# A change to a kernel

A Trainium2 kernel in raw Bass. Each change is traced through the code before it is run; then its result is given, and at the end why.

## The inputs

From the reference program:

~~~python
kernel_name = 'mk_adaln_d2_jaxref_r8_89d2e4'
~~~

The reference program's inputs, by name, type and shape:

~~~text
L0_attn_inputs: float32 [1, 2048, 128]
L0_attn_WQ: float32 [128, 128]
L0_attn_WK: float32 [128, 128]
L0_attn_WV: float32 [128, 128]
L0_ffn_Wr: float32 [128, 16]
L0_ffn_br: float32 [16]
L0_ffn_W1: float32 [16, 128, 512]
L0_ffn_b1: float32 [16, 512]
L0_ffn_W2: float32 [16, 512, 128]
L0_ffn_b2: float32 [16, 128]
L0_c: float32 [1, 128]
L0_wmod: float32 [128, 768]
L1_attn_W_qkvb: float32 [3088, 128]
L1_attn_W_o: float32 [128, 1024]
L1_attn_ln_g: float32 [128]
L1_attn_ln_b: float32 [128]
L1_ffn_gate_w: float32 [128, 16]
L1_ffn_gate_b: float32 [16]
L1_ffn_w1: float32 [16, 128, 176]
L1_ffn_b1: float32 [16, 176]
L1_ffn_w3: float32 [16, 128, 176]
L1_ffn_b3: float32 [16, 176]
L1_ffn_w2: float32 [16, 176, 128]
L1_ffn_b2: float32 [16, 128]
L1_ffn_sw1: float32 [128, 352]
L1_ffn_sb1: float32 [352]
L1_ffn_sw3: float32 [128, 352]
L1_ffn_sb3: float32 [352]
L1_ffn_sw2: float32 [352, 128]
L1_ffn_sb2: float32 [128]
L1_c: float32 [1, 128]
L1_wmod: float32 [128, 768]
~~~

## The kernel

This version passes the check below. Parts that the changes do not touch are left out, as marked.

~~~python
import functools
from contextlib import ExitStack
import concourse.bass as bass
from concourse import mybir
ALU = mybir.AluOpType
ACT = mybir.ActivationFunctionType
AX_X = mybir.AxisListType.X
F32 = mybir.dt.float32
BF16 = mybir.dt.bfloat16
I32 = mybir.dt.int32
U32 = mybir.dt.uint32
P = 128
EPS = 1e-5
def after(eng, sem, n):
    if isinstance(n, int) and n <= 0:
        return
    eng.wait_ge(sem, n)
def settle(eng, passed):
    eng.sem_inc(passed, 1)
def run_tiles(eng, n, unroll, work):
    deepest = max(lag for lag, _ in work)
    head = (-(-deepest // unroll) + 1) * unroll
    for s in range(head):
        for lag, stage in work:
            if 0 <= s - lag:
                stage(s - lag, (s - lag) % unroll, (s - lag) // unroll)
    with eng.Fori(head // unroll, n // unroll) as j:
        for u in range(unroll):
            for lag, stage in work:
                stage(unroll * j + (u - lag), (u - lag) % unroll, j + (u - lag) // unroll)
    for s in range(n, n + deepest):
        for lag, stage in work:
            if s - lag < n:
                stage(s - lag, (s - lag) % unroll, (s - lag) // unroll)
def run_unrolled(n, ring, work, steps=None):
    deepest = max(lag for lag, _ in work)
    for s in range(n + deepest if steps is None else steps):
# ... lines 38 to 43 stand in the diff
    for s in range(n + deepest):
        for lag, stage in work:
            t = s - lag
            if not 0 <= t < n:
                continue
            if stage is None:
                entries[t] = look_up(t, 1)[0]
            else:
                stage(t, t % ring, t // ring, entries[t])
def build(nc, x, WQ, WK, WV, Wr0, br0, W1, b1, W2, b2, c01, wmod0, wmod1,
          WqkvbT, WoT, ln_g, ln_b, Wr1, br1, w1, b1e, w3, b3e, w2, b2e,
          sw1, sb1, sw3, sb3, sw2, sb2, out):
    T, D = x.shape
    NT = T // P
# ... lines 58 to 66 left out
    HD = NH * DH
    BAND = 32
    WIN = P + 2 * BAND
    PADT = T + 2 * BAND
# ... lines 71 to 81 left out
    with ExitStack() as ctx:
# ... lines 83 to 86 left out
        bank = ctx.enter_context(nc.psum_tensor("bank", [P, 8, 512], F32))
        xres = sb("xres", [P, NT * D])
        hT = sb("hT", [P, PADT])
        big = sb("big", [P, 2 * E * H0])
        NW, LEAD = 8, 2
# ... lines 92 to 100 left out
        Wa = sb("Wa", [P, 3, D])
# ... lines 102 to 113 left out
        band = sb("band", [P, WIN])
        before = sb("before", [P, P], BF16)
# ... lines 116 to 125 left out
        gB = sb("gB", [P, 2, 2, D])
        gates = sb("gates", [P, NT, TOPK])
        lnG = sb("lnG", [P, 2, D])
        hblk = sb("hblk", [P, PADT // (2 * BAND)])
        hwin = sb("hwin", [P, 2, NT])
        htot = sb("htot", [P, 1])
# ... lines 132 to 140 left out
        tiles_int = sb("tiles_int", [E, 2, P], I32)
        cumt = sb("cumt", [P, 3, E])
        sl = sb("sl", [P, 3])
        sums = sb("sums", [P, 6, NH])
# ... lines 145 to 156 stand in the diff
        pr = work[:, 4996:4996 + 4 * P].rearrange("p (b n) -> p b n", b=2)
        pT = work[:, 5508:5508 + 4 * P].rearrange("p (b n) -> p b n", b=2)
        ends_of = [a.rearrange("p (t w) -> p t w", w=VW)
                   for a in (rows_all[:, 0:NT // 2 * VW], work[:, 6020:6020 + NT // 2 * VW])]
        free = ob + 12 * D
        ef = (work[:, 0:2 * HD], big[:, free:free + 2 * HD])
        rf = (work[:, 2 * HD:4 * HD], big[:, free + 2 * HD:free + 4 * HD])
        vc = work[:, 4 * HD:5 * HD]
        vT = work[:, 5 * HD:6 * HD]
        cent = sb("cent", [P, P])
        wo_sums = sb("wo_sums", [P, HD // P])
        h3T = [work[:, 6 * HD + P * b:6 * HD + P * b + P] for b in range(4)]
        yg = [big[:, ob + 2 * D * b:ob + 2 * D * (b + 1)] for b in range(4)]
# ... lines 170 to 187 left out
        ld_c1 = sem("ld_c1")
# ... lines 189 to 191 left out
        s_mod, s_mod_used, s_mod_ready = sem("mod_products"), sem("mod_used"), sem("mod_ready")
# ... lines 193 to 217 left out
        def ln_scale(dve, n, src, t, b):
            dve.wait_ge(n["rstd"], 2 * t + 2)
            dve.tensor_scalar(n["xn"][t % len(n["xn"])], src, n["mv"][:, b, 0:1], n["r"][:, b, 1:2],
                              ALU.subtract, ALU.mult).then_inc(n["normed"], 1)
# ... lines 222 to 257 left out
                "exps": sem(n + "exps"),
                "rank": sem(n + "rank"),
                "placed": sem(n + "placed"),
# ... lines 261 to 329 left out
        def of_group(part, steps):
            def stage(t, b, q):
                if b % 2:
                    part(t, b // 2, 2 * q + b // 2, steps * (2 * q + b // 2))
# ... lines 334 to 342 left out
        def pe_rank(pe, r, t, b, q):
# ... lines 344 to 348 left out
            for i in range(2):
# ... lines 350 to 354 left out
                last = pe.matmul(o, ones[:, :], macc[:, r["layer"], 1, :], start=False, stop=True)
# ... lines 356 to 416 left out
        a_st, a_mv, a_rstd, a_xT, a_h = sem("a_stats"), sem("a_moments"), sem("a_rstd"), sem("a_xT"), sem("a_h")
        a_n = sem("a_normed")
        a_kp, a_vp, a_k, a_v = sem("a_k"), sem("a_v"), sem("a_k_copied"), sem("a_v_copied")
        a_hs, a_tail = sem("a_block_sums"), sem("a_tails")
        a_w, a_wr = sem("a_outside_values"), sem("a_outside_rows")
        b_q, b_qT, b_s, b_sm = sem("b_q"), sem("b_qT"), sem("b_scores"), sem("b_masked")
        b_nm, b_p, b_pT, b_pTc = sem("b_negmax"), sem("b_exp"), sem("b_pT"), sem("b_pTc")
# ... lines 424 to 438 left out
        DS, TAILS = 9, 4 + NT // 4
# ... lines 440 to 454 left out
        def table(engine, entries, at, top):
            def look_up(t, count):
                _, values = nc.values_load_multi_w_load_instructions(
# ... lines 458 to 476 left out
        def _(sp):
# ... lines 478 to 506 left out
            for l in range(2):
# ... lines 508 to 549 left out
                def weights1(t, b, q):
# ... lines 551 to 553 left out
                    for k, (w, bias) in enumerate(((w1, b1e), (w3, b3e))):
                        sp.dma_start(w13v[:, e, k, :], w[e, :, :].rearrange("e d h -> d e h")).then_inc(ld_w1, 16)
                        sp.dma_start(bv[:, e, k, :], bias[e, :].rearrange("(a e) h -> a e h", a=1)
                                     .to_broadcast([P, 1, H1])).then_inc(ld_w1, 16)
                    sp.dma_start(w2s.rearrange("p (e c d) -> p e c d", e=E, c=2)[:, e, :, :],
                                 w2[e, :, :].rearrange("e (c p) d -> p e c d", p=K1)).then_inc(ld_w1, 16)
                    sp.dma_start(b2B[:, :].rearrange("p (e d) -> p e d", e=E)[:, e, :],
                                 b2e[e, :].rearrange("(a e) d -> a e d", a=1).to_broadcast([P, 1, D])).then_inc(ld_w1, 16)
# ... lines 562 to 587 left out
        def _(pool):
# ... lines 589 to 591 left out
            pool.memset(macc[:, :, :, :], 0.0)
            pool.memset(hT[:, 0:BAND], 0.0)
            pool.memset(hT[:, BAND + T:PADT], 0.0)
# ... lines 595 to 600 stand in the diff
            pool.memset(before[:, :], 1.0)
            pool.memset(upto[:, :], 1.0)
            pool.iota(expert_id[:, :], [[1, E]], base=0, channel_multiplier=0, allow_small_or_imprecise_dtypes=True)
# ... lines 604 to 609 left out
            pool.affine_select(out=band[:, :], in_=band[:, :], compare_op=ALU.is_ge, fill=0.0, base=0,
                               pattern=[[1, WIN]], channel_multiplier=-1)
            pool.memset(zeros[:, D:D + 1].bitcast(I32), NOWHERE)
            pool.affine_select(out=before[:, :], in_=before[:, :], compare_op=ALU.is_ge, fill=0.0, base=-1,
                               pattern=[[1, P]], channel_multiplier=-1)
            pool.affine_select(out=upto[:, :], in_=upto[:, :], compare_op=ALU.is_ge, fill=0.0, base=0,
                               pattern=[[1, E]], channel_multiplier=-1).then_inc(s_consts, 1)
            pool.wait_ge(s_consts, 2)
            pool.affine_select(out=band[:, :], in_=band[:, :], compare_op=ALU.is_ge, fill=0.0, base=2 * BAND - 1,
                               pattern=[[-1, WIN]], channel_multiplier=1).then_inc(s_consts, 1)
            def ends_ready(half):
                pool.memset(ends_of[half][0:2 * BAND, :, D:D + 1], 1.0).then_inc(a_tail, 1)
            def tails(g):
                pool.wait_ge(a_v, g + 2)
                pool.tensor_copy(ends_of[g // 2][0:2 * BAND, 4 * (g % 2):4 * (g % 2) + 4, 0:D],
                                 V[0:2 * BAND, 4 * g + 1:4 * g + 5, 0:D]).then_inc(a_tail, 1)
            pool.memset(V[:, :, D:D + 1], 1.0).then_inc(a_tail, 1)
            pool.tensor_copy(rows0[:, :, :, D:D + 1].rearrange("p t k a -> p (t k a)").bitcast(I32),
# ... lines 628 to 637 stand in the diff
                g = t // 2
                pool.wait_ge(ln2["normed"], t + 1)
                pool.wait_ge(router0["placed"], RANK * (g + 1))
                pool.wait_ge(router0["gated"], GATE * (g + 1))
                for i in range(2):
                    for k in range(TOPK):
# ... lines 644 to 651 stand in the diff
                    pool.indirect_dma_start(ys[l], bass.IndirectOffsetOnAxis(xg[b][:, D:D + 1].bitcast(I32), 0),
                                            yo[b], None,
                                            bounds_check=TOPK * T - 1, oob_is_err=False).then_inc(e_y[b], 16)
                return stage
            run_slots(pool, SLOTS, NX, [(0, scatter_results(0))])
            def add_results(t, b, q):
                pool.wait_ge(d_g[b // 2], 16 * (q + 1))
                for k in range(TOPK):
                    after(pool, d_x, 2 * t + k)
                    pool.tensor_tensor(xt(t), xt(t), yg[b][:, k * D:(k + 1) * D], ALU.add).then_inc(d_x, 1)
            def product(t, b, q):
                pool.wait_ge(d_f, 2 * t + 2)
                f = ef[b % 2]
                pool.tensor_tensor(rf[b % 2][:, 0:HD], f[:, 0:HD], f[:, HD:2 * HD], ALU.mult).then_inc(d_qk, 1)
            def residual(t, b, q):
                pool.wait_ge(ln4["normed"], t + 1)
                pool.tensor_tensor(ya[b], ln4["xn"][b], lnG[:, 0, :], ALU.mult).then_inc(d_y, 1)
                pool.wait_ge(d_y, 3 * t + 1)
                pool.tensor_tensor(ya[b], ya[b], lnG[:, 1, :], ALU.add).then_inc(d_y, 1)
                pool.wait_ge(d_y, 3 * t + 2)
                pool.tensor_tensor(xt(t), xt(t), ya[b], ALU.add).then_inc(d_y, 1)
            def double1(t, b, q):
                pool_double(pool, router1, t, b)
            def send1(i):
                def stage(t, b, q):
                    if b % 2 == 0:
                        return
                    g = t // 2
                    pool.wait_ge(router1["placed"], RANK * (g + 1))
                    pool.wait_ge(router1["doubled"], 2 * (t + i) if i else 2 * t)
                    for k in range(TOPK):
                        c = 2 * i + k
                        pool.indirect_dma_start(xs[1], bass.IndirectOffsetOnAxis(router1["at"][:, g, c:c + 1], 0),
                                                rows[:, (t - 1 + i) % NR, k, :], None).then_inc(sent1(g), 16)
# ... lines 686 to 690 left out
        def _(act):
            act.dma_start(wmod[:, 0, :], wmod0).then_inc(ld_c, 16)
            act.preload_act_table_set("natural_log_exp_and_others")
            for k, w in ((1, WK), (2, WV)):
                act.dma_start(Wa[:, k, :], w).then_inc(ld_attn, 16)
            act.wait_ge(ld_silu, 16)
            act.activation(sc[:, 0, :], cT[:, :], ACT.Exp, scale=-1.0).then_inc(s_silu_act, 1)
            act.dma_start(wmod[:, 1, :], wmod1).then_inc(ld_c1, 16)
            act.dma_start(Wa[:, 0, :], WQ).then_inc(ld_attn, 16)
# ... lines 700 to 707 left out
            def hidden(g):
                act.wait_ge(a_xT, g + 1)
                act.activation(hT[:, 512 * g + BAND:512 * (g + 1) + BAND], bank[:, g % 2, :], ACT.Identity,
# ... lines 711 to 717 stand in the diff
            hidden(0)
            deviations(2)
            hidden(1)
# ... lines 721 to 730 stand in the diff
                act.copy(qT[:, b % 2, :], bank[:, 0, 0:P]).then_inc(b_qT, 1)
            def exps(t, b, q):
                act.wait_ge(b_nm, t + 1)
                after(act, b_pT, t - 1)
                act.activation(pr[:, b % 2, 0:WIN + 1], sm[:, b % 2, 0:WIN + 1], ACT.Exp,
                               bias=st6[:, 2, b:b + 1]).then_inc(b_p, 1)
            def probs(t, b, q):
                act.wait_ge(b_pT, t + 1)
                after(act, b_o, t - 1)
                act.copy(pT[:, b % 2, :], bank[:, 3, 0:2 * P]).then_inc(b_pTc, 1)
            def modulate0(t, b, q):
                act_modulate(act, router0, t, b)
            def deviation2(t, b, q):
# ... lines 744 to 751 stand in the diff
                    after(act, e_h, l * SLOTS + t - 1)
                    act.activation(xgT[b % 2], bank[:, ends[b % 2], 0:P], ACT.Identity,
                                   bias=scale_shift[0], scale=scale_shift[1]).then_inc(e_xTc, 1)
                return stage
            def relu(t, b, q, e):
                act.wait_ge(e_h, t + 1)
                after(act, e_o, t - 1)
                for c in range(C0 // 2):
                    last = act.activation(hbT[b % 2][:, c * P:(c + 1) * P], hidden_half(b, c), ACT.Relu,
                                          bias=b1c[:, bass.ds(e * C0 + c, 1)])
                last.then_inc(e_hTc, 1)
            zero_rows(act, mybir.EngineType.Activation, 0, E // 2, E // 2)
            act.wait_ge(s_mod_ready, 5)
# ... lines 765 to 771 left out
            def negatives(k, ready, bk):
                def stage(t, b, q):
                    act.wait_ge(ready, t + 1)
                    after(act, d_sum, DS * (t - 2) + 6)
                    act.activation(rf[b % 2][:, k * HD:(k + 1) * HD], bank[:, bk:bk + 2, :].rearrange("p a n -> p (a n)"),
                                   ACT.Relu, scale=-1.0).then_inc(d_e, 1)
                return stage
            def exponentials(k):
                def stage(t, b, q):
                    act.wait_ge(d_e, 4 * t + 2 * k + 1)
                    act.activation(ef[b % 2][:, k * HD:(k + 1) * HD], rf[b % 2][:, k * HD:(k + 1) * HD], ACT.Exp,
                                   scale=-1.0).then_inc(d_e, 1)
# ... lines 784 to 791 left out
            def values_turned(t, b, q):
                after(act, d_o, t)
                for k in range(2):
                    act.wait_ge(d_vT, 2 * t + k + 1)
                    act.copy(vT[:, k * 512:(k + 1) * 512], bank[:, 4 + k, :]).then_inc(d_vTc, 1)
# ... lines 797 to 828 left out
            def ones_row(d):
                act.copy(sh_gated[d][-1][last_rows:last_rows + 1, :].rearrange("p (a n) -> p a n", n=P),
                         ones[last_rows:last_rows + 1, :].unsqueeze(1).to_broadcast([1, 512 // P, P])).then_inc(f_one, 1)
# ... lines 832 to 857 left out
            def act_turned(t, b, q, e):
                act.wait_ge(e_hT, t + 1)
                act.wait_ge(e_o, SLOTS + t - 1)
                act.copy(hbT[b % 2][0:K1, 0:2 * P], bank[0:K1, 3 + b % 2, 0:2 * P]).then_inc(e_hTc, 1)
# ... lines 862 to 864 left out
            act.activation(router1["ex"][:, :], router1["dx"][:, :], ACT.Exp).then_inc(router1["exps"], 1)
        @block.vector
        def _(dve):
            steps = [0]
            def link(ins):
                steps[0] += 1
                ins.then_inc(s_silu, 1)
                dve.wait_ge(s_silu, steps[0])
            dve.wait_ge(s_silu_act, 1)
            link(dve.tensor_scalar(sc[:, 1, :], sc[:, 0, :], 1.0, None, ALU.add))
            link(dve.reciprocal(sc[:, 2, :], sc[:, 1, :]))
            link(dve.tensor_tensor(sc[:, 3, :], sc[:, 2, :], cT[:, :], ALU.mult))
            dve.tensor_copy(siluB[:, :, :], sc[:, 3, :].unsqueeze(2).to_broadcast([P, 2, P])).then_inc(s_mod_used, 1)
# ... lines 878 to 882 left out
            def moments(g):
                dve.wait_ge(a_st, 4 * (g + 1))
                settle(dve, passed)
# ... lines 886 to 908 stand in the diff
                for t in range(4 * g, 4 * g + 4):
                    dve.tensor_scalar(xn1[:, t % 8, :], xt(t), mv1[:, t, 0:1], r1[:, 1, t:t + 1],
                                      ALU.subtract, ALU.mult).then_inc(a_n, 1)
# ... lines 912 to 915 left out
            dve.wait_ge(s_mod, 1)
            columns(0)
# ... lines 918 to 920 left out
            scaled(1)
            stats(3)
            moments(3)
# ... lines 924 to 976 stand in the diff
                dve.tensor_scalar(st6[:, 2, b:b + 1], st6[:, 0, b:b + 1], -1.0, None, ALU.mult).then_inc(b_nm, 1)
            def inverse(t, b, q):
                dve.wait_ge(b_o, t + 1)
                dve.reciprocal(st6[:, 1, b:b + 1], bank[:, 4, D:D + 1]).then_inc(b_inv, 1)
            def add_attended(t, b, q):
                dve.wait_ge(b_inv, t + 1)
                dve.scalar_tensor_tensor(xt(t), bank[:, 4, 0:D], st6[:, 1, b:b + 1], xt(t),
                                         ALU.mult, ALU.add).then_inc(b_x, 1)
            def measure2(t, b, q):
# ... lines 986 to 989 left out
            def norm2(t, b, q):
                dve.wait_ge(ln2["rstd"], 2 * t + 2)
                dve.tensor_scalar(rows0[:, t, :, 0:D], xt(t).unsqueeze(1).to_broadcast([P, TOPK, D]),
# ... lines 993 to 1003 stand in the diff
            def tiles_of_experts(l):
                step = functools.partial(table_step, l)
                dve.wait_ge(t_cnt, l + 1)
                dve.tensor_copy(counts[:, :], count_row).then_inc(t_counted, 1)
                step(1, dve.tensor_scalar(tiles_int[:, 0, :], by_row, float(P - 1), None, ALU.add))
                step(2, dve.tensor_scalar(tiles_int[:, 1, :], tiles_int[:, 0, :], 7, None, ALU.logical_shift_right))
                step(3, dve.tensor_copy(tiles_per[:, :], tiles_int[:, 1, :]))
            def places_of_slots(l):
# ... lines 1012 to 1015 left out
                step(6, dve.tensor_tensor(cumt[:, 2, :], cumt[:, 0, :], cumt[:, 1, :], ALU.mult))
# ... lines 1017 to 1029 left out
            def relu_half(t, b, q, e):
                dve.wait_ge(e_h, t + 1)
                after(dve, e_o, t - 1)
                for c in range(C0 // 2, C0):
                    last = dve.tensor_scalar(hbT[b % 2][:, c * P:(c + 1) * P], hidden_half(b, c),
                                             b1c[:, bass.ds(e * C0 + c, 1)], 0.0, ALU.add, ALU.max)
                last.then_inc(e_hb, 1)
            def biased(t, b, q, e):
                dve.wait_ge(e_h, SLOTS + t + 1)
                after(dve, e_act, t - 1)
                dve.tensor_tensor(hb[b % 2][:, 0:2 * H1], bank[:, 1 + b % 2, 0:2 * H1],
                                  bias_big[:, bass.ds(e * 2 * H1, 2 * H1)], ALU.add).then_inc(e_hb, 1)
            def result(t, b, q, e):
                dve.wait_ge(e_o, t + 1)
                after(dve, e_yo, t - 1)
                dve.tensor_tensor(yb[b % 2], bank[:, 5 + b % 2, 0:D], b2B[:, bass.ds(e * D, D)],
                                  ALU.add).then_inc(e_yb, 1)
            def gated_result(t, b, q, e):
                dve.wait_ge(e_yb, t + 1)
# ... lines 1049 to 1055 stand in the diff
            experts = table(mybir.EngineType.DVE, tbl, P, E - 1)
            run_slots(dve, SLOTS, NX, [(3, result), (0, None), (3, gated_result), (1, relu_half)], experts)
            dve.wait_ge(ld_l1, 16 * (4 + 2 * (1 + len(SC)) + len(SC) + 1))
            for k in range(2):
                link(dve.tensor_tensor(lnG[:, k, :], lnB[:, k, :], gB[:, 1, 0, :], ALU.mult))
            link(dve.tensor_scalar(cent[:, :], ident[:, :], -1.0 / D, None, ALU.add))
            link(dve.reduce_sum(wo_sums[:, :], Wo[:, :, :], AX_X))
            link(dve.scalar_tensor_tensor(Wo[:, :, :], wo_sums[:, :].unsqueeze(2).to_broadcast([P, HD // P, D]), -1.0 / D,
                                          Wo[:, :, :], ALU.mult, ALU.add))
            for c, (a, m) in enumerate(SC):
                m += c == len(SC) - 1
                link(dve.tensor_tensor(sw2s[0:m, c, :], sw2s[0:m, c, :], gB[0:m, 1, 1, :], ALU.mult))
# ... lines 1068 to 1070 left out
            def feature(k):
                def stage(t, b, q):
                    dve.wait_ge(d_e, 4 * t + 2 * k + 2)
                    dve.scalar_tensor_tensor(ef[b % 2][:, k * HD:(k + 1) * HD],
                                             bank[:, 2 * k:2 * k + 2, :].rearrange("p a n -> p (a n)"), 0.0,
                                             ef[b % 2][:, k * HD:(k + 1) * HD], ALU.max, ALU.add).then_inc(d_f, 1)
                return stage
            def feature_sums(t, b, q):
                dve.wait_ge(d_f, 2 * t + 2)
                dve.reduce_sum(qk_sums[:, :, :], ef[b % 2].rearrange("p (k h d) -> p k h d", k=2, h=NH), AX_X).then_inc(d_sum, 1)
            def sums_product(t, b, q):
                dve.wait_ge(d_sum, DS * t + 1)
                dve.tensor_tensor(sums[:, 1, :], qk_sums[:, 0, :], qk_sums[:, 1, :], ALU.mult).then_inc(d_sum, 1)
# ... lines 1084 to 1091 left out
            def sigmoid(t, b, q):
                dve.wait_ge(d_sum, DS * t + 4)
                dve.tensor_tensor(sums[:, 4, :], sums[:, 3, :], eb[:, b % 2, 2, :], ALU.mult).then_inc(d_sum, 1)
            def qk_reduced(t, b, q):
                dve.wait_ge(d_qk, t + 1)
                dve.reduce_sum(sums[:, 0, :], rf[b % 2][:, 0:HD].rearrange("p (h d) -> p h d", h=NH), AX_X).then_inc(d_sum, 1)
            def coefficient(t, b, q):
                dve.wait_ge(d_sum, DS * t + 6)
                dve.scalar_tensor_tensor(sums[:, 5, :], sums[:, 0, :], float(DH) ** -0.5, sums[:, 4, :],
                                         ALU.mult, ALU.mult).then_inc(d_sum, 1)
            def weighted(t, b, q):
# ... lines 1103 to 1106 left out
                for k in range(2):
                    n = NH // 2
                    dve.tensor_tensor(vc[:, k * 512:(k + 1) * 512].rearrange("p (h d) -> p h d", h=n),
                                      bank[:, 4 + k, :].rearrange("p (h d) -> p h d", h=n),
                                      sums[:, 5, k * n:(k + 1) * n].unsqueeze(2).to_broadcast([P, n, DH]),
                                      ALU.mult).then_inc(d_sum, 1)
# ... lines 1113 to 1125 left out
            picks, places = pick_parts(dve, router1), place_parts(dve, router1)
# ... lines 1127 to 1200 left out
            def result1(t, b, q, e):
                dve.wait_ge(e_o, SLOTS + t + 1)
                after(dve, e_yo, SLOTS + t - 1)
                dve.tensor_tensor(yb[b % 2], bank[:, 5 + b % 2, 0:D], b2B[:, bass.ds(e * D, D)],
                                  ALU.add).then_inc(e_yb, 1)
            def scaled_result1(t, b, q, e):
                dve.wait_ge(e_yb, SLOTS + t + 1)
                after(dve, e_y[b], moved(1, t))
                dve.tensor_tensor(yo[b], yb[b % 2], gB[:, 1, 1, :], ALU.mult).then_inc(e_yo, 1)
            def gated(t, b, q, e):
                dve.wait_ge(e_silu, t + 1)
                dve.tensor_tensor(act1[b % 2], act1[b % 2], hb[b % 2][:, H1:2 * H1], ALU.mult).then_inc(e_act, 1)
# ... lines 1213 to 1215 left out
            dve.wait_ge(router1["exps"], 1)
            dve.reduce_sum(router1["se"][:, 0, :], ex1, AX_X).then_inc(router1["gated"], 1)
# ... lines 1218 to 1220 left out
            dve.tensor_tensor(gates[:, :, :], top_ex, router1["se"][:, 1, :].unsqueeze(2).to_broadcast([P, NT, TOPK]),
                              ALU.mult).then_inc(router1["gated"], 1)
            dve.wait_ge(router1["gated"], 5)
            def add_result(t, k):
                y = y_all[:, (2 * t + k) * D:(2 * t + k + 1) * D]
                dve.scalar_tensor_tensor(xt(t), y, gates[:, t, k:k + 1], xt(t),
                                         ALU.mult, ALU.add).then_inc((g_first, g_x)[k], 1)
# ... lines 1228 to 1235 left out
        def _(pe):
            pe.wait_ge(s_mod_used, 1)
            pe.wait_ge(ld_c, 16)
            def mod_columns(l):
# ... lines 1240 to 1253 stand in the diff
                for i in range(4):
                    last = pe.transpose(bank[:, g % 2, i * P:(i + 1) * P], xn1[:, (4 * g + i) % 8, :], ident[:, :])
# ... lines 1256 to 1317 stand in the diff
                after(pe, b_pTc, t)
                for k in range(2):
                    last = pe.transpose(bank[:, 3, k * P:(k + 1) * P], pr[:, b % 2, k * P:(k + 1) * P], ident[:, :])
# ... lines 1321 to 1330 stand in the diff
                pe.matmul(o, pT[:, b % 2, P:2 * P], ends_of[t // (NT // 2)][:, t % (NT // 2), :],
                          start=False, stop=True).then_inc(b_o, 1)
            def router_turn0(t, b, q):
                pe_transpose(pe, router0, t, b)
            def router_logits0(t, b, q):
                if b % 2 == 0 and t >= 2:
# ... lines 1337 to 1346 stand in the diff
                pe.matmul(count_row, ones[:, 0:1], macc[:, l, 0, :], start=True, stop=False)
                pe.matmul(count_row, ones[:, 0:1], macc[:, l, 1, :], start=False, stop=True)
                pe.matmul(by_row, macc[:, l, 0, :], ones[:, :], start=True, stop=False)
                pe.matmul(by_row, macc[:, l, 1, :], ones[:, :], start=False, stop=True).then_inc(t_cnt, 1)
# ... lines 1351 to 1353 left out
            def turn_slots(l):
                pe.wait_ge(t_dve, 11 * l + 11)
                for k in range(2):
                    last = pe.matmul(value_row[:, k * P:(k + 1) * P], slot_vals[:, k:k + 1], ident[:, :],
                                     start=True, stop=True)
                last.then_inc(t_val, 1)
# ... lines 1360 to 1364 left out
            def slot_turn(l):
                def stage(t, b, q, e):
                    pe.wait_ge(e_x[b], landed(l, t) + (32 if l == 0 else 16))
                    after(pe, e_xTc, l * SLOTS + t - 1)
                    pe.transpose(bank[:, ends[b % 2], 0:P], xg[b][:, 0:D], ident[:, :]).then_inc(e_xT, 1)
                return stage
            def slot_hidden(t, b, q, e):
# ... lines 1372 to 1374 left out
                for c in range(C0):
                    last = pe.matmul(hidden_half(b, c), w1r[t % NW][:, c * P:(c + 1) * P], xgT[b % 2],
                                     start=True, stop=True)
                last.then_inc(e_h, 1)
# ... lines 1379 to 1383 left out
            def slot_out(t, b, q, e):
# ... lines 1385 to 1387 left out
                for c in range(C0):
                    last = pe.matmul(bank[:, 5 + b % 2, 0:D], hbT[b % 2][:, c * P:(c + 1) * P],
                                     W2s[:, bass.ds(e * H0 + c * D, D)], start=(c == 0), stop=(c == C0 - 1))
                last.then_inc(e_o, 1)
            pe.wait_ge(ld_w0, 32 + 16 * E)
            pe.transpose(bank[:, 3, 0:E * C0], b1r[:, :], ident[0:E * C0, 0:E * C0]).then_inc(s_mod, 1)
            pe.wait_ge(s_mod_ready, 5)
# ... lines 1395 to 1407 left out
            def project(k, s):
                def stage(t, b, q):
                    pe.wait_ge(d_h, t + 1)
                    after(pe, d_f, 2 * (t - 1) + k + 1) if k < 2 else after(pe, d_vTc, 2 * t)
                    for i in range(2):
                        last = pe.matmul(bank[:, 2 * k + i, :], h3T[b], Wqkvb[:, k * HD + i * 512:k * HD + (i + 1) * 512],
                                         start=True, stop=True)
                    last.then_inc(s, 1)
# ... lines 1416 to 1420 left out
            def turn_values(t, b, q):
                pe.wait_ge(d_sum, DS * (t + 1))
                for k in range(2):
                    for c in range(4):
                        last = pe.transpose(bank[:, 4 + k, c * P:(c + 1) * P], vc[:, (4 * k + c) * P:(4 * k + c + 1) * P],
                                            ident[:, :])
                    last.then_inc(d_vT, 1)
            def attn_out(t, b, q):
# ... lines 1429 to 1431 left out
                for c in range(HD // P):
                    last = pe.matmul(attn1, vT[:, c * P:(c + 1) * P], Wo[:, c, :],
# ... lines 1434 to 1490 left out
            def shared_out(t):
                pe.wait_ge(f_g, len(SC) * (t + 2))
                after(pe, f_x, t)
                for i in range(4):
                    o = bank[:, 6, i * D:(i + 1) * D]
                    for c, (a, m) in enumerate(SC):
                        m += c == len(SC) - 1
                        last = pe.matmul(o, sh_gated[t % 2][c][0:m, i * P:(i + 1) * P], sw2s[0:m, c, :],
# ... lines 1499 to 1516 left out
            def slot_turn_act(t, b, q, e):
                pe.wait_ge(e_act, t + 1)
                after(pe, e_hTc, SLOTS + t - 1)
                for c in range(2):
                    last = pe.transpose(bank[0:K1, 3 + b % 2, c * P:(c + 1) * P], act1[b % 2][:, c * K1:(c + 1) * K1],
                                        ident[:, :])
                last.then_inc(e_hT, 1)
            def slot_out1(t, b, q, e):
                pe.wait_ge(e_hTc, SLOTS + t + 1)
                after(pe, e_yb, SLOTS + t - 1)
                for c in range(2):
                    last = pe.matmul(bank[:, 5 + b % 2, 0:D], hbT[b % 2][0:K1, c * P:(c + 1) * P],
# ... lines 1529 to 1533 left out
def kernel(**inputs):
# ... lines 1535 to 1538 left out
    T, D = a["L0_attn_inputs"].shape[1:]
# ... lines 1540 to 1566 left out
~~~

## The check

Each version is built for the chip and then run in the instruction-level simulator with its race detector on. The run must end, and the outputs must be finite and agree with the reference within bounds. A version can fail by a data race, a semaphore race, a deadlock, NaN or inf, wrong values, a read of memory that it has not written, or a refusal by the build. The simulator fills memory that was never written with NaN and refuses most reads of bytes that still belong to an earlier tile. The race detector takes semaphore waits and drains, with what follows from them, as order. Queue order serves between TensorE's matmuls and transposes, except in the row-tile case below; on another engine it does not order a compute instruction's write after an earlier compute instruction's read, whatever the distance. It also counts as data races, when nothing orders them, two engines on one PSUM bank and 32-partition quadrant, reads included; two matmuls from different row tiles of one tiling mode into one bank and quadrant; and two Pool instructions in which different Q7 cores both read or both write the same 16 partitions, the cores being counted from each operand's start partition. A wait on an engine's compute instruction covers its earlier compute instructions. Most reads of SBUF or PSUM bytes last written under another tensor's name are refused, padding included.

## Change 1, to the kernel above

~~~diff
--- before.py
+++ after.py
@@ -38,6 +38,20 @@
         for lag, stage in work:
             if 0 <= s - lag < n:
                 stage(s - lag, (s - lag) % ring, (s - lag) // ring)
+def run_led(n, ring, work, beside):
+    def placed(stage):
+        def in_turn(v):
+            if v < 2 or v >= 4:
+                t = v if v < 2 else v - 2
+                stage(t, t % ring, t // ring)
+        return in_turn
+    deepest = max(lag for lag, _ in work)
+    staged = [(lag, placed(stage)) for lag, stage in work]
+    for s in range(n + 2 + deepest):
+        beside(s)
+        for lag, stage in staged:
+            if 0 <= s - lag < n + 2:
+                stage(s - lag)
 def run_slots(eng, n, ring, work, look_up=None):
     deepest = max(lag for lag, _ in work)
     entries = [None] * n
@@ -145,12 +159,12 @@
         qk_sums = sb("qk_sums", [P, 2, NH])
         eb = sb("eb", [P, 2, 4, NH])
         work = sb("work", [P, 7168])
-        wmod = work[:, 4352:4352 + 12 * D].rearrange("p (l n) -> p l n", l=2)
+        wmod = big[:, 4096 + 12 * D:4096 + 24 * D].rearrange("p (l n) -> p l n", l=2)
         kT = work[:, 0:PADT]
         VW = D + 1
         V = work[:, PADT:PADT + (NT + 1) * VW].rearrange("p (t w) -> p t w", w=VW)
-        siluB = work[:, 5888:5888 + 2 * P].rearrange("p (l n) -> p l n", l=2)
-        gtmp = work[:, 4352:4352 + 12 * D].rearrange("p (k c n) -> p k c n", k=3, c=4)
+        siluB = big[:, 4096 + 24 * D:4096 + 24 * D + 2 * P].rearrange("p (l n) -> p l n", l=2)
+        gtmp = big[:, 4096:4096 + 12 * D].rearrange("p (k c n) -> p k c n", k=3, c=4)
         xn1 = work[:, 6144:6144 + 8 * D].rearrange("p (b n) -> p b n", b=8)
         sm = work[:, 4352:4352 + 2 * (WIN + 2)].rearrange("p (b n) -> p b n", b=2)
         qT = work[:, 4740:4740 + 2 * P].rearrange("p (b n) -> p b n", b=2)
@@ -595,6 +609,8 @@
             pool.memset(kT[:, 0:BAND], 0.0)
             pool.memset(kT[:, BAND + T:PADT], 0.0)
             pool.memset(rows_all[:, :], 0.0)
+            pool.memset(sm[:, :, WIN:WIN + 2], 0.0)
+            pool.memset(pr[:, :, WIN + 1:2 * P], 0.0)
             pool.iota(result_row[:, :, :], [[TOPK * P, NT], [1, TOPK]], base=0, channel_multiplier=TOPK)
             pool.memset(ident[:, :], 0.0)
             pool.memset(band[:, :], 1.0)
@@ -628,10 +644,6 @@
                              result_row[:, :, :].rearrange("p t k -> p (t k)")).then_inc(a_tail, 1)
             ends_ready(0)
             tails(0)
-            tails(1)
-            tails(2)
-            ends_ready(1)
-            tails(3)
             def send0(t, b, q):
                 if b % 2 == 0:
                     return
@@ -644,8 +656,13 @@
                         c = 2 * i + k
                         pool.indirect_dma_start(xs[0], bass.IndirectOffsetOnAxis(router0["at"][:, g, c:c + 1], 0),
                                                 rows0[:, t - 1 + i, k, :], None).then_inc(router0["sent"][b // 2], 16)
-            pool.wait_ge(a_tail, TAILS)
-            run_unrolled(NT, 4, [(0, send0)])
+            tails(1)
+            tails(2)
+            ends_ready(1)
+            send0(1, 1, 0)
+            tails(3)
+            for t in range(3, NT, 2):
+                send0(t, t % 4, t // 4)
             def scatter_results(l):
                 def stage(t, b, q, e):
                     pool.wait_ge(e_yo, l * SLOTS + t + 1)
@@ -711,7 +728,7 @@
                                bias=mcol[:, 0, 0:1], scale=mcol[:, 0, 1:2]).then_inc(a_h, 1)
             def keys(g):
                 act.wait_ge(a_kp, g + 1)
-                act.copy(kT[:, 512 * g + BAND:512 * (g + 1) + BAND], bank[:, 2 + g % 2, :]).then_inc(a_k, 1)
+                act.copy(kT[:, 512 * g + BAND:512 * (g + 1) + BAND], bank[:, 2, :]).then_inc(a_k, 1)
             deviations(0)
             deviations(1)
             act.wait_ge(s_mod_ready, 2)
@@ -721,10 +738,10 @@
             deviations(3)
             keys(0)
             hidden(2)
-            keys(1)
             hidden(3)
-            keys(2)
-            keys(3)
+            def beside(s):
+                if s in (4, 6, 9):
+                    keys({4: 1, 6: 2, 9: 3}[s])
             def queries(t, b, q):
                 act.wait_ge(b_q, t + 1)
                 after(act, b_s, t - 1)
@@ -744,8 +761,8 @@
                 ln_deviation(act, ln2, t, b)
             def exps0(t, b, q):
                 act_exps(act, router0, t, b, q)
-            run_unrolled(NT, 4, [
-                (3, probs), (2, exps), (0, queries), (5, modulate0), (4, deviation2), (6, exps0)])
+            run_led(NT, 4, [
+                (3, probs), (2, exps), (0, queries), (5, modulate0), (4, deviation2), (6, exps0)], beside)
             def tokens(l, scale_shift):
                 def stage(t, b, q, e):
                     act.wait_ge(e_xT, l * SLOTS + t + 1)
@@ -886,23 +903,28 @@
                 for t in range(4 * g, 4 * g + 4):
                     dve.bn_aggr(mv1[:, t, :], stats1[:, t, :]).then_inc(a_mv, 1)
             def columns(l):
-                cols = bank[:, 7, 4 * l:4 * l + 4].rearrange("p (k i) -> p k i", k=2)
+                cols = bank[:, (7, 3)[l], 4 * l:4 * l + 4].rearrange("p (k i) -> p k i", k=2)
                 mcols = mcol[:, l, :].rearrange("p (k i) -> p k i", k=2)
                 dve.tensor_scalar(mcols[:, :, 0], cols[:, :, 0], 1.0, None, ALU.mult).then_inc(s_mod_ready, 1)
                 dve.tensor_scalar(mcols[:, :, 1], cols[:, :, 1], 1.0, None, ALU.add).then_inc(s_mod_ready, 1)
-            def gate_vectors():
-                g = bank[:, 6, :].rearrange("p (c n) -> p c n", c=4)
-                link(dve.tensor_scalar(gtmp[:, 0, :, :], g, -1.0, None, ALU.mult))
-                link(dve.tensor_tensor(gtmp[:, 1, :, :], gtmp[:, 0, :, :], g, ALU.max))
-                link(dve.tensor_scalar(gtmp[:, 0, :, :], gtmp[:, 1, :, :], 0.25, None, ALU.max))
-                link(dve.tensor_scalar(gtmp[:, 2, :, :], g, 0.0, 2.0, ALU.is_ge, ALU.mult))
-                link(dve.scalar_tensor_tensor(gB[:, :, :, :].rearrange("p l k n -> p (l k) n"), gtmp[:, 2, :, :], -1.0,
-                                              gtmp[:, 0, :, :], ALU.add, ALU.mult))
+            def gate_vectors(bk, first, last):
+                c = slice(first, last)
+                g = bank[:, bk, :].rearrange("p (c n) -> p c n", c=4)[:, c, :]
+                link(dve.tensor_scalar(gtmp[:, 0, c, :], g, -1.0, None, ALU.mult))
+                link(dve.tensor_tensor(gtmp[:, 1, c, :], gtmp[:, 0, c, :], g, ALU.max))
+                link(dve.tensor_scalar(gtmp[:, 0, c, :], gtmp[:, 1, c, :], 0.25, None, ALU.max))
+                link(dve.tensor_scalar(gtmp[:, 2, c, :], g, 0.0, 2.0, ALU.is_ge, ALU.mult))
+                link(dve.scalar_tensor_tensor(gB[:, :, :, :].rearrange("p l k n -> p (l k) n")[:, c, :], gtmp[:, 2, c, :],
+                                              -1.0, gtmp[:, 0, c, :], ALU.add, ALU.mult))
             def values(g):
                 dve.wait_ge(a_vp, g + 1)
                 dve.tensor_tensor(V[:, 4 * g:4 * (g + 1), 0:D],
-                                  bank[:, 4 + g % 2, :].rearrange("p (i n) -> p i n", i=4),
+                                  bank[:, (4, 5, 2, 2)[g], :].rearrange("p (i n) -> p i n", i=4),
                                   gB[:, 0, 0, :].unsqueeze(1).to_broadcast([P, 4, D]), ALU.mult).then_inc(a_v, 1)
+            def last_values():
+                dve.wait_ge(a_vp, NT // 4 + 1)
+                dve.tensor_tensor(V[0:2 * BAND, NT, 0:D], bank[0:2 * BAND, 2, 0:D],
+                                  gB[0:2 * BAND, 0, 0, :], ALU.mult).then_inc(a_v, 1)
             def scaled(g):
                 dve.wait_ge(a_rstd, 2 * g + 2)
                 after(dve, a_xT, g - 1)
@@ -924,53 +946,56 @@
             scaled(2)
             scaled(3)
             dve.wait_ge(s_mod, 2)
-            gate_vectors()
-            columns(1)
+            gate_vectors(6, 0, 1)
             def block_sums(g):
                 n = 8 + (g == NT // 4 - 1)
                 dve.wait_ge(a_h, g + 1)
                 dve.reduce_sum(hblk[:, 8 * g:8 * g + n],
                                hT[:, 512 * g:512 * g + 2 * BAND * n].rearrange("p (j n) -> p j n", n=2 * BAND),
                                AX_X).then_inc(a_hs, 1)
-            dve.memset(sm[:, :, WIN:WIN + 2], 0.0)
-            dve.memset(pr[:, :, WIN + 1:2 * P], 0.0)
-            for g in range(NT // 4 - 1):
+            for g in range(NT // 4):
                 block_sums(g)
-                values(g)
-            block_sums(NT // 4 - 1)
-            dve.wait_ge(a_hs, NT // 4)
-            dve.reduce_sum(htot[:, :], hblk[:, :], AX_X).then_inc(a_hs, 1)
-            even = hblk[:, 0:2 * NT].rearrange("p (t k) -> p t k", k=2)
-            dve.tensor_tensor(hwin[:, 0, :], even[:, :, 0], even[:, :, 1], ALU.add).then_inc(a_hs, 1)
-            dve.wait_ge(a_hs, NT // 4 + 2)
-            dve.scalar_tensor_tensor(hwin[:, 1, :], hwin[:, 0, :], htot[:, :],
-                                     hblk[:, 1:2 * NT + 1].rearrange("p (t k) -> p t k", k=2)[:, :, 1],
-                                     ALU.subtract, ALU.add).then_inc(a_hs, 1)
-            values(NT // 4 - 1)
-            dve.wait_ge(a_vp, NT // 4 + 1)
-            dve.tensor_tensor(V[0:2 * BAND, NT, 0:D], bank[0:2 * BAND, 4, 0:D],
-                              gB[0:2 * BAND, 0, 0, :], ALU.mult).then_inc(a_v, 1)
+            def window_sums():
+                dve.wait_ge(a_hs, NT // 4)
+                dve.reduce_sum(htot[:, :], hblk[:, :], AX_X).then_inc(a_hs, 1)
+                even = hblk[:, 0:2 * NT].rearrange("p (t k) -> p t k", k=2)
+                dve.tensor_tensor(hwin[:, 0, :], even[:, :, 0], even[:, :, 1], ALU.add).then_inc(a_hs, 1)
+                dve.wait_ge(a_hs, NT // 4 + 2)
+                dve.scalar_tensor_tensor(hwin[:, 1, :], hwin[:, 0, :], htot[:, :],
+                                         hblk[:, 1:2 * NT + 1].rearrange("p (t k) -> p t k", k=2)[:, :, 1],
+                                         ALU.subtract, ALU.add).then_inc(a_hs, 1)
             dve.wait_ge(s_consts, 3)
-            def outside_rows(half):
-                def stage(t, b, q):
-                    if t != half:
-                        return
-                    if half == 0:
-                        dve.wait_ge(a_tail, 3)
-                    dve.wait_ge(a_w, 2 * half + 1)
+            def outside_rows(g):
+                half = g // 2
+                dve.wait_ge(a_w, g + 1)
+                if g % 2 == 0:
+                    dve.wait_ge(a_tail, 3)
                     dve.memset(ends_of[half][2 * BAND:2 * BAND + 1, :, D:D + 1], float(T - WIN)).then_inc(a_wr, 1)
-                    for g in (2 * half, 2 * half + 1):
-                        dve.wait_ge(a_w, g + 1)
-                        dve.scalar_tensor_tensor(ends_of[half][2 * BAND:2 * BAND + 1, 4 * (g % 2):4 * (g % 2) + 4, 0:D],
-                                                 bank[2 * BAND:2 * BAND + 1, 6 + g % 2, :].rearrange("p (i n) -> p i n", i=4),
-                                                 -1.0, gB[2 * BAND:2 * BAND + 1, 0, 0, :].unsqueeze(1).to_broadcast([1, 4, D]),
-                                                 ALU.mult, ALU.mult).then_inc(a_wr, 1)
-                return stage
+                dve.scalar_tensor_tensor(ends_of[half][2 * BAND:2 * BAND + 1, 4 * (g % 2):4 * (g % 2) + 4, 0:D],
+                                         bank[2 * BAND:2 * BAND + 1, (6, 7, 2, 2)[g], :].rearrange("p (i n) -> p i n", i=4),
+                                         -1.0, gB[2 * BAND:2 * BAND + 1, 0, 0, :].unsqueeze(1).to_broadcast([1, 4, D]),
+                                         ALU.mult, ALU.mult).then_inc(a_wr, 1)
+            def beside(s):
+                if s == 0:
+                    window_sums()
+                    values(0)
+                elif s == 1:
+                    values(1)
+                elif s in (2, 3, 6, 9):
+                    outside_rows({2: 0, 3: 1, 6: 2, 9: 3}[s])
+                elif s in (4, 5):
+                    values(s - 2)
+                elif s == 8:
+                    last_values()
+                elif s == 11:
+                    dve.wait_ge(s_mod, 3)
+                    columns(1)
+                    gate_vectors(2, 1, 4)
             def masked(t, b, q):
                 dve.wait_ge(b_s, t + 1)
                 after(dve, b_p, t - 1)
                 settle(dve, passed)
-                dve.tensor_tensor_reduce(sm[:, b % 2, 0:WIN], bank[:, 1 + b % 2, 0:WIN], band[:, :],
+                dve.tensor_tensor_reduce(sm[:, b % 2, 0:WIN], bank[:, 1, 0:WIN], band[:, :],
                                          float(D) ** -0.5, 0.0, ALU.mult, ALU.max, st6[:, 0, b:b + 1]).then_inc(b_sm, 1)
             def negated(t, b, q):
                 dve.wait_ge(b_sm, t + 1)
@@ -993,11 +1018,11 @@
                                   ln2["mv"][:, b, 0:1], ln2["r"][:, b, 1:2],
                                   ALU.subtract, ALU.mult).then_inc(ln2["normed"], 1)
             picks, places = pick_parts(dve, router0), place_parts(dve, router0)
-            run_unrolled(NT, 4, [
-                (0, outside_rows(0)), (0, outside_rows(1)), (6, places[0]), (5, picks[1]), (3, measure2),
+            run_led(NT, 4, [
+                (6, places[0]), (5, picks[1]), (3, measure2),
                 (6, places[1]), (5, picks[2]), (3, moments2), (6, places[2]), (0, masked),
                 (5, picks[3]), (6, places[3]), (2, inverse), (5, picks[4]), (0, negated), (2, add_attended),
-                (4, picks[0]), (3, norm2)])
+                (4, picks[0]), (3, norm2)], beside)
             def table_step(l, k, ins):
                 ins.then_inc(t_dve, 1)
                 dve.wait_ge(t_dve, 11 * l + k)
@@ -1049,7 +1074,7 @@
                 after(dve, e_y[b], moved(0, t))
                 dve.scalar_tensor_tensor(yo[b], yb[b % 2], xg[b][:, D + 1:D + 2], gB[:, 0, 1, :],
                                          ALU.mult, ALU.mult).then_inc(e_yo, 1)
-            dve.wait_ge(s_mod, 3)
+            dve.wait_ge(s_mod, 4)
             dve.tensor_copy(b1c[:, :], bank[:, 3, 0:E * C0]).then_inc(s_mod_ready, 1)
             dve.wait_ge(ld_w0, 32 + 16 * E)
             dve.wait_ge(s_mod_ready, 5)
@@ -1240,14 +1265,12 @@
                 for k in range(2):
                     for i in range(2):
                         c = 4 * l + 2 * k + i
-                        last = pe.matmul(bank[:, 7, c:c + 1], wmod[:, l, (3 * k + i) * D:(3 * k + i + 1) * D],
+                        last = pe.matmul(bank[:, (7, 3)[l], c:c + 1], wmod[:, l, (3 * k + i) * D:(3 * k + i + 1) * D],
                                          sc[:, 3, l:l + 1], start=True, stop=True)
                 return last
-            def mod_rows(l):
-                for k in range(2):
-                    last = pe.matmul(bank[:, 6, (2 * l + k) * D:(2 * l + k + 1) * D], siluB[:, l, :],
-                                     wmod[:, l, (3 * k + 2) * D:(3 * k + 3) * D], start=True, stop=True)
-                return last
+            def mod_row(bk, l, k):
+                return pe.matmul(bank[:, bk, (2 * l + k) * D:(2 * l + k + 1) * D], siluB[:, l, :],
+                                 wmod[:, l, (3 * k + 2) * D:(3 * k + 3) * D], start=True, stop=True)
             def turn(g):
                 pe.wait_ge(a_n, 4 * (g + 1))
                 after(pe, a_h, g - 1)
@@ -1256,62 +1279,86 @@
                 last.then_inc(a_xT, 1)
             def key_group(g):
                 pe.wait_ge(a_h, g + 1)
-                after(pe, a_k, g - 1)
-                pe.matmul(bank[:, 2 + g % 2, :], Wa[:, 1, :], hT[:, 512 * g + BAND:512 * (g + 1) + BAND],
+                pe.matmul(bank[:, 2, :], Wa[:, 1, :], hT[:, 512 * g + BAND:512 * (g + 1) + BAND],
                           start=True, stop=True).then_inc(a_kp, 1)
             def value_group(g):
-                after(pe, a_v, g - 1)
+                pe.wait_ge(a_h, g + 1)
                 for i in range(4):
                     t = 4 * g + i
-                    last = pe.matmul(bank[:, 4 + g % 2, i * D:(i + 1) * D], hT[:, t * P:(t + 1) * P], Wa[:, 2, :],
+                    last = pe.matmul(bank[:, (4, 5, 2, 2)[g], i * D:(i + 1) * D], hT[:, t * P:(t + 1) * P], Wa[:, 2, :],
                                      start=True, stop=True)
                 last.then_inc(a_vp, 1)
             mod_columns(0).then_inc(s_mod, 1)
             pe.wait_ge(s_consts, 3)
             turn(0)
-            mod_rows(0)
+            mod_row(6, 0, 0).then_inc(s_mod, 1)
             turn(1)
             pe.wait_ge(ld_attn, 48)
             key_group(0)
             turn(2)
-            pe.wait_ge(ld_c1, 16)
-            mod_columns(1)
-            mod_rows(1).then_inc(s_mod, 1)
-            value_group(0)
-            key_group(1)
             turn(3)
-            value_group(1)
-            key_group(2)
-            value_group(2)
-            key_group(3)
-            value_group(3)
-            pe.wait_ge(a_v, NT // 4 - 1)
-            pe.matmul(bank[0:2 * BAND, 4, 0:D], hT[:, T:T + 2 * BAND], Wa[:, 2, :],
-                      start=True, stop=True).then_inc(a_vp, 1)
-            def outside_products(half):
-                def stage(t, b, q):
-                    if t != half:
-                        return
+            def outside_products(g):
+                for i in range(4):
+                    last = pe.matmul(bank[2 * BAND:2 * BAND + 1, (6, 7, 2, 2)[g], i * D:(i + 1) * D],
+                                     hwin[:, 1, 4 * g + i:4 * g + i + 1], Wa[:, 2, :], start=True, stop=True)
+                last.then_inc(a_w, 1)
+            def beside(s):
+                if s == 0:
+                    value_group(0)
+                elif s == 1:
+                    value_group(1)
+                elif s == 2:
                     pe.wait_ge(a_hs, NT // 4 + 3)
-                    pe.wait_ge(s_mod_ready, 4)
-                    after(pe, a_wr, 3 * half)
-                    for g in (2 * half, 2 * half + 1):
-                        for i in range(4):
-                            last = pe.matmul(bank[2 * BAND:2 * BAND + 1, 6 + g % 2, i * D:(i + 1) * D],
-                                             hwin[:, 1, 4 * g + i:4 * g + i + 1], Wa[:, 2, :], start=True, stop=True)
-                        last.then_inc(a_w, 1)
-                return stage
+                    outside_products(0)
+                elif s == 3:
+                    pe.wait_ge(s_mod_ready, 2)
+                    outside_products(1)
+                elif s == 4:
+                    pe.wait_ge(a_k, 1)
+                    key_group(1)
+                elif s == 5:
+                    pe.wait_ge(a_k, 2)
+                    value_group(2)
+                elif s == 6:
+                    pe.wait_ge(a_v, 3)
+                    key_group(2)
+                elif s == 7:
+                    pe.wait_ge(a_k, 3)
+                    value_group(3)
+                elif s == 8:
+                    pe.wait_ge(a_v, 4)
+                    outside_products(2)
+                elif s == 9:
+                    pe.wait_ge(a_wr, 5)
+                    key_group(3)
+                elif s == 10:
+                    pe.wait_ge(a_k, 4)
+                    pe.matmul(bank[0:2 * BAND, 2, 0:D], hT[:, T:T + 2 * BAND], Wa[:, 2, :],
+                              start=True, stop=True).then_inc(a_vp, 1)
+                elif s == 11:
+                    pe.wait_ge(a_v, NT // 4 + 1)
+                    outside_products(3)
+                elif s == 12:
+                    pe.wait_ge(a_wr, 6)
+                    pe.wait_ge(ld_c1, 16)
+                    mod_row(2, 0, 1)
+                    mod_row(2, 1, 0)
+                    mod_row(2, 1, 1)
+                elif s == 13:
+                    pe.wait_ge(b_pTc, NT - 6)
+                    mod_columns(1).then_inc(s_mod, 1)
             pe.wait_ge(ld_router, 64)
             def query(t, b, q):
                 after(pe, b_qT, t)
+                if t == 0:
+                    pe.wait_ge(a_h, NT // 4)
                 pe.matmul(bank[:, 0, 0:P], Wa[:, 0, :], hT[:, bass.ds(t * P + BAND, P)],
                           start=True, stop=True).then_inc(b_q, 1)
             def score(t, b, q):
                 pe.wait_ge(b_qT, t + 1)
-                if t == 0:
-                    pe.wait_ge(a_k, NT // 4)
-                after(pe, b_sm, t - 1)
-                pe.matmul(bank[:, 1 + b % 2, 0:WIN], qT[:, b % 2, :], kT[:, bass.ds(t * P, WIN)],
+                pe.wait_ge(a_k, min(NT // 4, (t * P + P + BAND - 1) // 512 + 1))
+                after(pe, b_sm, t)
+                pe.matmul(bank[:, 1, 0:WIN], qT[:, b % 2, :], kT[:, bass.ds(t * P, WIN)],
                           start=True, stop=True).then_inc(b_s, 1)
             def turn_probs(t, b, q):
                 pe.wait_ge(b_p, t + 1)
@@ -1321,10 +1368,11 @@
                 last.then_inc(b_pT, 1)
             def attend(t, b, q):
                 pe.wait_ge(b_pTc, t + 1)
-                if t == 0:
-                    pe.wait_ge(a_v, NT // 4 + 1)
-                    pe.wait_ge(a_wr, NT // 4 + 2)
-                    pe.wait_ge(a_tail, TAILS)
+                if t % 4 == 0:
+                    g = t // 4
+                    pe.wait_ge(a_v, g + 2)
+                    pe.wait_ge(a_wr, g + 2 + g // 2)
+                    pe.wait_ge(a_tail, (4, 5, 7, TAILS)[g])
                 after(pe, b_x, t)
                 o = bank[:, 4, 0:VW]
                 pe.matmul(o, pT[:, b % 2, 0:P], V[:, t, :], start=True, stop=False)
@@ -1337,10 +1385,12 @@
                     pe.wait_ge(router0["picked"], PICK[0] * (t // 2 - 1) + 1)
                 pe_logits(pe, router0, t, b)
             def rank0(t, b, q):
+                if t == 1:
+                    pe.wait_ge(a_wr, 3)
                 pe_rank(pe, router0, t, b, q)
-            run_unrolled(NT, 4, [
-                (0, outside_products(0)), (0, outside_products(1)), (6, router_logits0), (0, query),
-                (7, rank0), (1, score), (5, router_turn0), (3, attend), (2, turn_probs)])
+            run_led(NT, 4, [
+                (6, router_logits0), (0, query),
+                (7, rank0), (1, score), (5, router_turn0), (3, attend), (2, turn_probs)], beside)
             def count_experts(l):
                 r = routers[l]
                 pe.wait_ge(r["placed"], RANK * (NT // 2))
~~~

### Trace

1. The hunks, in order.
 - `run_led` is new: `beside(s)` comes first at each s, then the stages, with trips v=2 and v=3 empty.
 - `wmod`, `siluB` and `gtmp` move from `work` to `big`.
 - Pool takes over the `sm` and `pr` memsets, and interleaves `tails` with `send0`.
 - ACT: keys all use bank 2, and groups 1 to 3 move to s=4, 6, 9.
 - DVE: `columns` uses banks 7 and 3, `gate_vectors` is split, values use banks 4, 5, 2, 2, and `last_values`, `window_sums` and `outside_rows` move into `beside`. Scores use bank 1 only.
 - The `s_mod` wait for `b1c` becomes 4.
 - PE: `mod_row`, groups and outside products move into `beside(0..13)`. `score`, `attend` and `rank0` get new waits.

2. Sizes. Four groups of four tiles (`(4, 5, 2, 2)[g]`, `512 * g`, and halves of NT // 2 = 8 filled by `4 * (g % 2)`) give NT=16 and D=128. Then PADT=2112, VW=129 and V occupies 2112 to 4305. `sm` is 4352 to 4740, `pr` 4996 to 5508, `pT` 5508 to 6020, `ends_of[1]` 6020 to 7052, and `xn1` 6144 to 7168.

3. `run_led` by hand. `placed` runs `t = v if v < 2 else v - 2` and skips v=2 and 3. A stage of lag L runs t=0 at s=L, t=1 at s=L+1, t=2 at s=L+4, and in general t at s=t+L+2 for t≥2. The last v is 17, so t=15: all sixteen tiles run once.

4. Are the new `a_k`, `a_v`, `a_wr` and `a_tail` waits in `attend` and `score` enough? Score t reads `kT` up to column t*128+191, and group g fills 32+512g onward. The needed group is (t*128+159)//512: t=0 gives 1 group, t=3 gives 2, t=15 is capped at 4. Pool's `a_tail` runs: ones of V 1, rows 2, `ends_ready(0)` 3, tails(0) 4, tails(1) 5, tails(2) 6, `ends_ready(1)` 7, tails(3) 8. The tuple (4, 5, 7, TAILS=8) matches. `a_wr` reaches 2, 3, 5, 6 after groups 0 to 3, and g+2+g//2 gives the same. These close.

5. Is bank 2 safely shared? Its chain is key 0, key 1 after `a_k` 1, value 2 after `a_k` 2, key 2 after `a_v` 3, value 3 after `a_k` 3, outside 2 after `a_v` 4, key 3 after `a_wr` 5, the last values after `a_k` 4, outside 3 after `a_v` 5, and mod rows after `a_wr` 6. Each writer waits for the previous reader, so no collision in the Trainium skill's bank-and-quadrant sense arises there.

6. Do the early steps of `beside` block one another?
 - DVE s=4 `values(2)` needs PE s=5, which needs `a_k` 2 from ACT s=4; key group 1 is at PE s=4. Closed.
 - DVE s=5 `values(3)` stops before masked(3) until PE s=7. PE s=6 needs score 3 (`b_sm` 3, masked(2) of DVE s=4) and turn_probs 2 (`b_p` 3, negated(2) of DVE s=4). Both are available.
 - DVE s=6 `outside_rows(2)` needs `a_w` 3 from PE s=8, whose `a_v` 4 comes from DVE s=5.
 - DVE s=8 `last_values` needs PE s=10, which needs `a_k` 4 from ACT s=9.
 - DVE s=9 needs `a_w` 4 from PE s=11, which needs `a_v` 5 from DVE s=8.
 The printed chains advance to s=12. The router helpers' bodies are left out.

7. PE s=12: `pe.wait_ge(a_wr, 6)` is met by DVE s=9, then `ld_c1`, then three `mod_row` products into bank 2. That completes.

8. PE s=13: `pe.wait_ge(b_pTc, NT - 6)`, so the wait is for 10. Who raises `b_pTc`? Only `probs` on ACT, by one per tile: `act.copy(pT[:, b % 2, :], ...).then_inc(b_pTc, 1)`. The passing-side count agrees: `after(pe, b_pTc, t)` in `turn_probs` treats it as one per tile. Reaching 10 needs probs(9), which begins with `act.wait_ge(b_pT, t + 1)`, that is `b_pT` ≥ 10.

9. Who raises `b_pT` to 10? `turn_probs(9)` on PE, lag 2. By step 3 its trips are t=0 at s=2, t=1 at s=3, t=2 at s=6, t=8 at s=12 and t=9 at s=13. Within s=13, `beside(s)` precedes the loop over `staged`, and the wait stands on the PE's own queue. At that point the PE has issued nine turns, t=0 to 8, so `b_pT` can be at most 9 and `b_pTc` at most 9.

10. Could another increment fill the tenth count? In the printed lines `b_pTc` appears only in `probs` as an increment and in `turn_probs`, `attend` and `beside` as waits. Without the two skipped trips, t=10 would already have been turned at s=12 and the wait would be met; the skip lowers the count by two. So PE waits for ACT, ACT for PE, on every schedule.

11. Remaining places. `siluB` formerly filled work 5888 to 6144 on all partitions. `attend` takes `ends_of[1]` on all 128 partitions, but the printed writers of 6020 to 6144 now cover only partitions 0 to 64. The zero rows of `pT` would multiply unwritten bytes. Does this come earlier? The first such read is attend(8), lag 3, v=10, s=13, a staged call behind the blocked `beside`. It is not reached.

12. The `big` moves: the region's other users at that time are in left-out lines. `xn1` against `ends_of[1]` closes: the writers wait for `a_v` 4 or `a_w` 3, whose PE producers follow `turn(3)`. The Pool memsets of `sm` and `pr` no longer overlap `wmod` or `gtmp`.

13. Weighing. The unwritten partitions lie behind the s=13 wait. The wait for 10, with at most 9 obtainable before it, is certain and met first. The forecast is that PE and ACT stop for ever at s=13.

Verdict before the run: it deadlocks (chance of passing: 3 in 100).

### Result

The version deadlocked.

~~~text
DeadlockException: Deadlock detected!
simulate(): machine quiescent with 38 timeline(s) still parked — deadlock:
  core 0 I-10323: parked on SemWait { wait: SyncWait { sync_type: semaphore, id: 173, ant_name: Some("b_pTc"), wait_mode: sem_ge_imm, wait_value: Some(10), wait_reg: None }, receive_overhead_ns: 29 }
  core 0 I-2055: parked on SemWait { wait: SyncWait { sync_type: semaphore, id: 137, ant_name: Some("router0_placed"), wait_mode: sem_ge_imm, wait_value: Some(8), wait_reg: None }, receive_overhead_ns: 8 }
  core 0 I-3100: parked on SemWait { wait: SyncWait { sync_type: semaphore, id: 119, ant_name: Some("ln2_moments"), wait_mode: sem_ge_imm, wait_value: Some(14), wait_reg: None }, receive_overhead_ns: 8 }
[cut]
~~~

## Trying a fix

Steps 8 to 10 found it: `b_pTc` is parked at 10. Nine would hang too: `ln2_moments` 14 likely blocks ACT before probs(8), while DVE s=11 awaits `s_mod` 3. Bank 2's free columns need no such wait. Step 11's unwritten 6020 to 6144 is cleared also.

~~~diff
--- before.py
+++ after.py
@@ -612,4 +612,5 @@
             pool.memset(sm[:, :, WIN:WIN + 2], 0.0)
             pool.memset(pr[:, :, WIN + 1:2 * P], 0.0)
+            pool.memset(work[:, 6020:6144], 0.0)
             pool.iota(result_row[:, :, :], [[TOPK * P, NT], [1, TOPK]], base=0, channel_multiplier=TOPK)
             pool.memset(ident[:, :], 0.0)
@@ -904,5 +905,5 @@
                     dve.bn_aggr(mv1[:, t, :], stats1[:, t, :]).then_inc(a_mv, 1)
             def columns(l):
-                cols = bank[:, (7, 3)[l], 4 * l:4 * l + 4].rearrange("p (k i) -> p k i", k=2)
+                cols = bank[:, (7, 2)[l], 4 * l:4 * l + 4].rearrange("p (k i) -> p k i", k=2)
                 mcols = mcol[:, l, :].rearrange("p (k i) -> p k i", k=2)
                 dve.tensor_scalar(mcols[:, :, 0], cols[:, :, 0], 1.0, None, ALU.mult).then_inc(s_mod_ready, 1)
@@ -1266,5 +1267,5 @@
                     for i in range(2):
                         c = 4 * l + 2 * k + i
-                        last = pe.matmul(bank[:, (7, 3)[l], c:c + 1], wmod[:, l, (3 * k + i) * D:(3 * k + i + 1) * D],
+                        last = pe.matmul(bank[:, (7, 2)[l], c:c + 1], wmod[:, l, (3 * k + i) * D:(3 * k + i + 1) * D],
                                          sc[:, 3, l:l + 1], start=True, stop=True)
                 return last
@@ -1345,6 +1346,4 @@
                     mod_row(2, 1, 0)
                     mod_row(2, 1, 1)
-                elif s == 13:
-                    pe.wait_ge(b_pTc, NT - 6)
                     mod_columns(1).then_inc(s_mod, 1)
             pe.wait_ge(ld_router, 64)
~~~

PE raises `s_mod` to 3 at s=12, which the failed run had passed, so DVE s=11 proceeds. The modulation columns take 4 to 7 of bank 2 and the rows start at 128, so nothing overlaps, and `a_wr` 6 orders the earlier readers. The Pool memset precedes `s_consts` 3 and the `a_tail` counts. The left-out users of `big` and the router helpers may still hide a second fault. Chance of passing: 77 in 100.

The patched version passed the check.

The run confirms that the patched version finishes without the deadlock and passes; it was not run on a chip. Moving the columns to bank 2 cures the fault, adds no wait and gives up no part of the change. The memset of 6020 to 6144 was not tested alone, so its need is not proven by a run. That ACT is held before probs(8) rests on the left-out `ln_deviation`, which the try marked as likely.

## Why change 1 failed

The rule comes from the code: an engine's own later instructions cannot feed a wait ahead of them. Before the change `mod_columns(1)` ran before the attention loop, in bank 7 and without a wait on `probs`, so no tile count stood behind it. For the bytes of step 11 the old `siluB` at 5888 to 6144 did the writing on all partitions. A chip would hang too; the Trainium skill's page on debugging hangs lists unsatisfiable semaphore waits as a cause.

The trace in hindsight. Steps 8 to 10 decided it: ten required, at most nine obtainable before the wait.

Step 10 names only the loop of PE and ACT. DVE's `s_mod` wait at s = 11 likely closes a second one through `deviation2`, which step 6 did not follow; a wait for nine would likely have hung too. A wait for eight could be met, but `mod_columns(1)` would then write columns 4 to 7 of bank 3 with nothing to hold it until `probs(8)` has read them. Step 6 left the router helpers and step 12 the other users of `big` to omitted lines; the passing run shows no fault there.

The second fault, in step 11, is inferred from the printed writers alone; its read was not reached in the failing version, since s = 13 blocks first. The patched version clears those bytes on Pool before attend(8) can read them.

To carry over. When a wait is placed in a side step ahead of a pipelined loop's stages, count how many tiles that same engine has already issued at that step, with skipped trips included, and compare the count with the waited value. Then check that the engines feeding the count are not themselves held by what stands behind the wait.
